# A change to a kernel

A Trainium2 kernel in Tile. Each change is traced through the code before it is run; then its result is given, and at the end why.

## The inputs

From the reference program:

~~~python
kernel_name = 'mk_hybrid_d1_jaxref_r4_37da21'
~~~

The reference program's inputs, by name, type and shape:

~~~text
L0_attn_a_x: float32 [2, 2048, 256]
L0_attn_a_Wqkv: float32 [256, 192]
L0_attn_a_Wout: float32 [64, 256]
L0_attn_a_bout: float32 [256]
L0_attn_b_Wq: float32 [256, 256]
L0_attn_b_bq: float32 [256]
L0_attn_b_Wk: float32 [256, 256]
L0_attn_b_bk: float32 [256]
L0_attn_b_Wv: float32 [256, 256]
L0_attn_b_bv: float32 [256]
L0_attn_b_Wo: float32 [256, 256]
L0_attn_b_bo: float32 [256]
L0_ffn_ln_gamma: float32 [256]
L0_ffn_ln_beta: float32 [256]
L0_ffn_abel_w: float32 [256, 256]
L0_ffn_abel_b: float32 [256]
L0_ffn_moe_gate_w: float32 [256, 8]
L0_ffn_moe_gate_b: float32 [8]
L0_ffn_ew1: float32 [8, 256, 512]
L0_ffn_eb1: float32 [8, 512]
L0_ffn_ew2: float32 [8, 512, 256]
L0_ffn_eb2: float32 [8, 256]
L0_ffn_gens: float32 [3, 256, 256]
L0_ffn_gc_w: float32 [512, 1]
L0_ffn_gc_b: float32 [1]
~~~

## The kernel

This version passes the check below. Parts that the changes do not touch are left out, as marked.

~~~python
import math
from contextlib import ExitStack
import numpy as np
import concourse.bass as bass
import concourse.tile as tile
from concourse import mybir
from concourse.bass import ds
from concourse.masks import make_identity, make_causal_mask, make_upper_triangular
F32 = mybir.dt.float32
F16 = mybir.dt.float16
BF16 = mybir.dt.bfloat16
I32 = mybir.dt.int32
# ... lines 13 to 19 left out
P = 128
NB = 2
SEQ = 2048
NT = SEQ // P
C = 256
NE = 8
HID = 512
NJ = 2 * NT + NE - 1
C1 = C + 1
ND = C + NE
# ... lines 30 to 33 left out
W = 2 * C + 8
DEEP = 3
ARENA = 8192
DEBUG = 1
SIG = 2.0 ** -(9 + LNXS)
# ... lines 39 to 45 stand in the diff
    DMA_LEAD, DMA_DONE, HWDGE, SLACK, TABLES, AHEAD = 1300.0, 1000.0, 500.0, 60.0, 1300.0, 2500.0
    def __init__(self, spacer):
        self.ops, self.writes, self.reads, self.direct, self.spacer = [], {}, {}, False, spacer
        self.n = 0
        self.free = dict.fromkeys(self.ENGS, 0.0)
# ... lines 51 to 56 stand in the diff
            return ap, 0, 1, [(0, 1)]
        esz = mybir.dt.size(ap.dtype)
        dims = [list(d) for d in ap.ap]
        off = ap.offset
        if ap.space == DRAM or ap.space == bass.MemoryType.DRAM:
            n = 1 + sum((k - 1) * abs(st) for st, k in dims)
            return ap.name, 0, 1, [(off * esz, (off + n) * esz)]
        ps, pn = dims[0]
# ... lines 65 to 69 left out
        for st, k in reversed(dims[1:]):
# ... lines 71 to 97 left out
    def add(self, eng, fn, outs, ins, cost, xfer=0.0, group=None, const=(), tables=None):
        if self.direct:
# ... lines 100 to 105 stand in the diff
        rins = [self.region(a) for a in ins]
        routs = [self.region(a) for a in outs]
# ... lines 108 to 111 left out
        for r in routs:
            ws, rs = self.writes.setdefault(r[0], []), self.reads.setdefault(r[0], [])
            for rec in (ws, rs):
                keep = []
                for q, w in rec:
                    if self.meet(r, q) and not (rec is ws and group is not None and group == w.group):
# ... lines 118 to 126 left out
        o.need = 0
# ... lines 128 to 135 left out
    def flush(self, until=None):
        free = self.free
        ready = {e: [] for e in self.ENGS}
# ... lines 139 to 144 left out
        while left:
# ... lines 146 to 162 left out
            cost = o.cost
# ... lines 164 to 204 left out
class Eng:
    def __init__(self, order, name, engine):
        self.o, self.n, self.e = order, name, engine
    def __getattr__(self, m):
        f = getattr(self.e, m)
        def call(*a, **k):
# ... lines 211 to 218 left out
            fn = next((x for x in a if isinstance(x, AF)), None) if self.n == "ACT" else None
            tables = "gelu" if fn in GELU else "exp" if fn in EXP else None
            cost, xfer = self.price(m, outs, ins)
            return self.o.add(self.n, lambda: f(*a, **k), outs, ins, cost, xfer, tables=tables)
        return call
    def price(self, m, outs, ins):
# ... lines 225 to 231 left out
        ps = any(x.space == PSUM for x in outs + ins)
        size = max(mybir.dt.size(x.dtype) for x in outs + ins)
        if "dma_start" in m:
            o = outs[0] if outs[0].space != DRAM else ins[0]
            b = nfree(o) * o.shape[0] * mybir.dt.size(o.dtype)
# ... lines 237 to 245 left out
        if m == "memset":
            return 20.0 + 0.5 * n, 0.0
# ... lines 248 to 253 stand in the diff
    def tile(self, shape, dt, tag=None, name=None, bufs=None):
        tag = tag or name
        n = 1
        for k in shape[1:]:
            n *= k
        w = n * mybir.dt.size(dt) // 4 if n * mybir.dt.size(dt) % 4 == 0 else n * mybir.dt.size(dt) // 4 + 1
        if tag not in self.bufs:
            self.bufs[tag] = [self.alloc(max(w, 8), f"{tag}_{i}") for i in range(bufs or self.n)]
            self.at[tag] = 0
# ... lines 263 to 275 stand in the diff
        ctx.enter_context(tc.manual_schedule())
        _build(ctx, tc, I, out, stop)
def _build(ctx, tc, I, out, stop):
# ... lines 279 to 281 left out
    cp = pool("const", 1)
    pp = pool("psum", 1, space=PSUM)
    dp = pool("dram", 1, space=DRAM)
    pad = cp.tile([P, 8], F32, name="pad")
    order = Order(lambda: nc.gpsimd.memset(pad[:, 0:1], 0.0))
    build.order = order
    V, S, G, T, Q = (
# ... lines 289 to 291 left out
    def fresh(w, name):
        return cp.tile([P, w], F32, name=name)
    AR = cp.tile([P, ARENA], F32, name="AR")
    ends = {"prep": 0, "work": 0}
    def cut(which):
        def alloc(w, name):
            w = (w + 7) // 8 * 8
            a = AR[:, ends[which] : ends[which] + w]
            ends[which] += w
            assert ends[which] <= ARENA, (which, name, ends)
# ... lines 302 to 308 stand in the diff
        if tag not in banks:
            banks[tag] = [[pp.tile([P, 512], F32, name=f"{tag}{i}") for i in range(bufs)], 0]
# ... lines 311 to 313 left out
    def bS():
        return bank("S", 4)
    def bX():
        return bank("X", 2)
    def bO():
        return bank("O", 2)
# ... lines 320 to 326 left out
    ident = cp.tile([P, P], F32, name="ident")
# ... lines 328 to 352 left out
    G.iota(iotaj_i, pattern=[[1, NJ]], base=0, channel_multiplier=0)
# ... lines 354 to 356 left out
    G.iota(idi, pattern=[[1, 2], [2 * P, NT]], base=1, channel_multiplier=2)
    offi = cp.tile([P, NJ], I32, name="offi")
    G.iota(offi, pattern=[[P, NJ]], base=2 * SEQ + 1, channel_multiplier=1)
# ... lines 360 to 374 left out
    def absmax(dst, src, e=V):
        e.tensor_reduce(dst, src, AX.XY if len(src.shape) == 3 else AX.X, ALU.max, apply_absolute_value=True)
    def maxima(cols, k):
        ps = bX()
# ... lines 379 to 390 left out
    def powers(dst, fields, k):
        b = sm.tile([1, k], I32, tag="pw", name="pw")
        V.tensor_scalar(b, fields, 23, None, ALU.logical_shift_left)
        ps = bX()
        T.matmul(ps[:, :k], onesr, b.bitcast(F32), start=True, stop=True)
        V.tensor_copy(dst, ps[:, :k])
# ... lines 397 to 402 left out
    def split(hi, lo, src, scale):
        S.activation(hi, src, AF.Copy, scale=scale)
        V.scalar_tensor_tensor(lo, src, scale, hi, ALU.mult, ALU.subtract)
    def mm3(ps, lhs, rhs, first=True, last=True):
# ... lines 407 to 413 left out
    def load_x(b):
        for q in range(4):
            Q.dma_start(
                X[b][:, 4 * q : 4 * q + 4, :], I["x"][b, 512 * q : 512 * (q + 1)].rearrange("(t p) c -> p t c", p=P)
            )
    for _ in range(3):
        xn = lp.tile([P, C], F32, tag="xn", name="xn", bufs=3)
        G.memset(xn[:, C - 1 : C], XS)
    mv = {}
    def stats(b, ts, key):
        if ts[0] == 0:
            mv[b] = sm.tile([P, NT, 2], F32, tag=f"mv{b}", name="mv", bufs=2)
        for t in ts:
            st = sm.tile([P, 6], F32, tag="st", name="st", bufs=3)
            V.bn_stats(st, X[b][:, t, :])
            V.bn_aggr(mv[b][:, t, :], st)
    def rows(xr, b, t, m, r):
        xn = lp.tile([P, C], F32, tag="xn", name="xn", bufs=3)
# ... lines 432 to 439 stand in the diff
            stats(b, ts, "a")
            r = sm.tile([P, grp], F32, tag="lnr", name="lnr")
            u = sm.tile([P, grp], F32, tag="lnu", name="lnu")
            V.tensor_scalar(u, mv[b][:, g0 : g0 + grp, 1], EPS, None, ALU.add)
            rsqrt(r, u, grp)
            V.tensor_scalar(r, r, XS, None, ALU.mult)
            for h in range(g0, g0 + grp, 2):
                xr = lp.tile([P, 2, 2 * C], F16, tag="xr", name="xr", bufs=2)
                for k in range(2):
                    rows(xr[:, k, :], b, h + k, mv[b][:, h + k, 0:1], r[:, h + k - g0 : h + k - g0 + 1])
                Q.dma_start_transpose(
                    XT[:, h : h + 2].rearrange("p a b c -> p (a b) c"), xr.rearrange("p a b -> p (a b)")
                )
# ... lines 453 to 469 stand in the diff
    wg = cp.tile([P, 2, 2, C], F16, name="wg")
    wv = cp.tile([P, 2, 2, C], F16, name="wv")
    gcw = cp.tile([P, 2 * C], F32, name="gcw")
    hgcb = cp.tile([P, 1], F32, name="hgcb")
    sc_kv = cp.tile([P, 2], F32, name="sc_kv")
    sc_d = cp.tile([P, 2], F32, name="sc_d")
    sc_1 = cp.tile([P, 3], F32, name="sc_1")
    sc_2 = cp.tile([P, 3], F32, name="sc_2")
    sc_c = cp.tile([P, 5], F32, name="sc_c")
    def bcast_row(dst, row, q=None):
        (q or G).dma_start(dst, row.to_broadcast([P, row.shape[-1]]))
    def col2(dst, vec, q=None):
# ... lines 482 to 485 left out
    bout = wp.tile([1, C], F32, name="bout")
    bdm = wp.tile([64, 64], F32, name="bdm")
    const(bdm, lambda: make_block_mask(nc, bdm), 700.0)
    hot = wp.tile([1, P], F32, name="hot")
    G.memset(hot, 0.0)
    G.memset(hot[:, P - 1 : P], 1.0)
    zt = wp.tile([P, W // 2], F32, name="zt")
    G.memset(zt, 0.0)
    gam = wp.tile([P, 2], F32, name="gam")
    bet = wp.tile([P, 2], F32, name="bet")
    g255 = wp.tile([P, 1], F32, name="g255")
    col2(gam, I["ln_gamma"])
# ... lines 498 to 506 stand in the diff
        Q.dma_start(bout, I["bout"].unsqueeze(0))
        V.tensor_tensor(f, f, bc(r, 1, 2), ALU.subtract)
        mx = sm.tile([P, 1], F32, tag="mxc", name="mxc")
        absmax(mx, f)
        scale_pair(sc_kv, mx)
        split(wkv[:, :, 0, :], wkv[:, :, 1, :], f, sc_kv[:, 0:1])
        w255 = wp.tile([64, 1], F32, tag="w255", name="w255")
        V.tensor_copy(w255, wqT[:, C - 1 : C])
        V.tensor_scalar(wqT, wqT, w255, None, ALU.subtract)
    def bias_row(dst, n, wf, b_row):
        ps = bX()
# ... lines 518 to 539 stand in the diff
        scale_pair(sc_d, mx)
        split(wd[:, :, 0, :], wd[:, :, 1, :], f, sc_d[:, 0:1])
        bcast_row(gcw, I["gc_wT"])
        G.dma_start(hgcb, I["gc_b"].unsqueeze(0).to_broadcast([P, 1]))
        V.tensor_scalar(hgcb, hgcb, 0.5, None, ALU.mult)
    ssq = wp.tile([P, 2, NE], F32, name="ssq")
    onec = wp.tile([P, 1], F32, name="onec")
    G.memset(onec, 1.0)
    def squares(dst, f):
        junk = wp.tile([P, 2, HID], BF16, name="junk")
        S.activation(junk, f, AF.Square, accum_out=dst)
# ... lines 551 to 572 stand in the diff
        V.tensor_scalar(wm, wm, 1, None, ALU.add)
        V.tensor_scalar(wm, wm, 23, None, ALU.logical_shift_left)
        q = sm.tile([1, 2], F32, tag="qw1", name="qw1")
        V.tensor_scalar(q[:, 0:1], mx[:, 1:2], 2.0, None, ALU.mult)
        V.scalar_tensor_tensor(q[:, 0:1], mx[:, 2:3], float(C), q[:, 0:1], ALU.mult, ALU.add)
        V.scalar_tensor_tensor(q[:, 0:1], q[:, 0:1], wm.bitcast(F32), mx[:, 3:4], ALU.mult, ALU.add)
        e1 = fields(q[:, 0:1], 1)
        f3 = sm.tile([1, 3], I32, tag="sf3", name="sf3")
        V.tensor_scalar(f3[:, 0:1], e1, -1, 268, ALU.mult, ALU.add)
# ... lines 582 to 600 stand in the diff
    x2c = x3 * (1 + s177) / 352
    x4c = (-271 + 29 * s177) / (315 * x3)
    x5c = 11 * (-1 + s177) / (1260 * x3)
    x6c = 11 * (-9 + s177) / (5040 * x3)
    x7c = (89 - s177) / (5040 * x3 * x3)
# ... lines 606 to 612 stand in the diff
            for k in range(2):
                T.matmul(ps[:, m * n : (m + 1) * n], lT[:, k, m * P : (m + 1) * P], r[:, k, :n], start=k == 0, stop=k == 1)
    def tr256(ps, src):
        for j in range(2):
            for i in range(2):
# ... lines 618 to 623 stand in the diff
            mm256(ps, YT[g], Y[g])
            V.scalar_tensor_tensor(Y[g], Y[g], 2.0, v2(ps), ALU.mult, ALU.add)
        for g in range(3):
            pt = bS()
            tr256(pt, Y[g])
            S.copy(YT[g], v2(pt))
    def load_gens():
# ... lines 631 to 646 stand in the diff
        for g in range(3):
            ps = bS()
            mm256(ps, YT[g], Y[g])
            V.tensor_reduce(cs[:, 1, g, :], v2(ps), AX.X, ALU.add, apply_absolute_value=True)
            S.copy(A2[g], v2(ps))
        for g in range(3):
            pt = bS()
            tr256(pt, A2[g])
            S.copy(ZT[g], v2(pt))
        mx2 = wp.tile([P, 2], F32, name="mx2")
# ... lines 657 to 671 left out
        def k(i):
            return coef[:, i : i + 1]
        for g in range(3):
            V.tensor_scalar(Z[g], Y[g], k(0), None, ALU.mult)
            V.scalar_tensor_tensor(Z[g], A2[g], k(2), Z[g], ALU.mult, ALU.add)
            ps = bS()
            mm256(ps, ZT[g], Z[g])
            S.activation(A4[g], v2(ps), AF.Copy, scale=k(6))
        for g in range(3):
            V.scalar_tensor_tensor(Z[g], A2[g], k(3), A4[g], ALU.mult, ALU.add)
# ... lines 682 to 690 stand in the diff
            V.tensor_scalar(Y[g], Y[g], c[:, 0:1], None, ALU.mult)
            V.scalar_tensor_tensor(Y[g], A2[g], k(5), Y[g], ALU.mult, ALU.add)
            V.tensor_tensor(Y[g], Y[g], v2(ps), ALU.add)
        for g in range(3):
            pt = bS()
            tr256(pt, Y[g])
            S.copy(YT[g], v2(pt))
            yield
        for _ in range(SQ):
            squarings()
            yield
        ends_expm.append(order.ops[-1])
    ends_expm = []
    def more():
        order.flush(until=ends_expm[0])
        order.direct = True
        n = nc.values_load(nI[0:1, 0:1], min_val=0, max_val=40)
        with tc.For_i(0, n, 1):
# ... lines 709 to 730 stand in the diff
        V.tensor_reduce(sw, ps[0:1, :NE], AX.X, ALU.max)
        ew = fields(sw, 1)
        root(ew)
        mm = wp.tile([P, 1], F32, name="mm")
        absmax(mm, Rx)
# ... lines 736 to 758 stand in the diff
        ps = bX()
# ... lines 760 to 766 stand in the diff
            if k < 2:
                V.tensor_tensor(bf, bf, b3[:, k, :], ALU.subtract)
            Q.dma_start(b2r[k * NE : (k + 1) * NE, :], b3[:, k, :])
        yield
# ... lines 771 to 780 stand in the diff
            for k in range(2):
                V.tensor_scalar(t[n][:, k, :], t[n][:, k, :], col[:, k, :], None, ALU.subtract)
# ... lines 783 to 789 stand in the diff
        ps = bX()
        for m in range(2):
            for k in range(2):
                T.matmul(
                    ps[:, m * C : (m + 1) * C], t["Wv"][:, k, m * P : (m + 1) * P], t["WoT"][:, k, :],
                    start=k == 0, stop=k == 1 and m == 0,
                )
            if m == 1:
                T.matmul(ps[:, C:], hot, bor, start=False, stop=True)
        V.tensor_copy(fv, v2(ps))
        absmax(mm[:, 0:1], fg)
        absmax(mm[:, 1:2], fv)
        e = exponents(mm, 2)
        f = sm.tile([1, 5], I32, tag="sf5", name="sf5")
        V.tensor_scalar(f[:, 0:2], e, -1, 268, ALU.mult, ALU.add)
        V.tensor_scalar(f[:, 2:3], e[:, 0:1], 5 + LNXS, None, ALU.subtract)
        V.tensor_scalar(f[:, 4:5], e[:, 1:2], -1, 259, ALU.mult, ALU.add)
        V.tensor_copy(f[:, 3:4], f[:, 2:3])
        powers(sc_c, f, 5)
        V.tensor_scalar(sc_c[:, 3:4], sc_c[:, 3:4], -1.0, None, ALU.mult)
        split(wg[:, :, 0, :], wg[:, :, 1, :], fg, sc_c[:, 0:1])
        split(wv[:, :, 0, :], wv[:, :, 1, :], fv, sc_c[:, 1:2])
    gw = {}
    def a_ctx(b, XT):
        ct = bO()
        for g in range(4):
# ... lines 816 to 822 left out
            s1 = wp.tile([P, 4, 8], F32, tag="ks", name="ks", bufs=2)
# ... lines 824 to 838 left out
        ps = bX()
# ... lines 840 to 854 left out
    def a_out(b, XT):
        gt, sc = gw[b]
        for t in range(NT):
            ps = bO()
            mm3(ps[:, :C], lambda a, c: XT[:, t, 2 * a + c, :], lambda a, c: gt[:, c, a, :])
            V.scalar_tensor_tensor(X[b][:, t, :], ps[:, :C], sc[:, 1:2], X[b][:, t, :], ALU.mult, ALU.add)
            yield
# ... lines 862 to 864 left out
    def clear(b):
        for q in range(0, NJ, 3):
            Q.dma_start(xs[b][q * P : (q + 3) * P, :].rearrange("(n p) c -> p n c", p=P), bc(zt, 1, 3))
    def clear_ids(b):
        for a in range(2):
            Q.dma_start(
                xs[b][:, a * (W // 2 - 2) : a * (W // 2 - 2) + 2].rearrange("(j p) w -> p j w", p=P),
                zid.to_broadcast([P, NJ, 2]), allow_slow_non_contiguous=True,
            )
    fs = {}
    def scatter(b, last, at, row):
        key = f"sc{b}{last}"
        def go():
            ins = nc.gpsimd.indirect_dma_start(
                out=xs[b].rearrange("r (q c) -> (r q) c", c=2),
                out_offset=bass.IndirectOffsetOnAxis(ap=at.bitcast(U32), axis=0), in_=row, in_offset=None,
            )
            tc.declare_no_dep(ins.ins, group=key, reason="the rows of a batch go to places of their own")
            tc.add_to_no_dep_group(key, ins.ins)
        order.add("POOL", go, [xs[b]], [at, row], 1040.0, 370.0, group=key)
    def put(b, key, y, at):
        def go():
            ins = nc.gpsimd.indirect_dma_start(
                out=ys[b], out_offset=bass.IndirectOffsetOnAxis(ap=at.bitcast(U32), axis=0), in_=y, in_offset=None
            )
            tc.declare_no_dep(ins.ins, group=key, reason="each pair of a batch has a row of its own, and so has each row without one")
            tc.add_to_no_dep_group(key, ins.ins)
# ... lines 892 to 902 stand in the diff
        for g0 in range(0, NT, grp):
            ts = range(g0, g0 + grp)
            stats(b, ts, "f")
            u = sm.tile([P, 2, grp], F32, tag="fu", name="fu")
            r = sm.tile([P, 2, grp], F32, tag="fr", name="fr")
            V.tensor_scalar(u[:, 0, :], mv[b][:, g0 : g0 + grp, 1], EPS, None, ALU.add)
            V.scalar_tensor_tensor(u[:, 1, :], u[:, 0, :], EPS, mv[b][:, g0 : g0 + grp, 1], ALU.mult, ALU.add)
            rsqrt(r.rearrange("p a b -> p (a b)"), u.rearrange("p a b -> p (a b)"), 2 * grp)
            V.tensor_scalar(r1[:, g0 : g0 + grp], r[:, 0, :], 1.0, None, ALU.add)
            V.scalar_tensor_tensor(
                mr[:, g0 : g0 + grp], mv[b][:, g0 : g0 + grp, 0], -1.0, r[:, 0, :], ALU.mult, ALU.mult
# ... lines 914 to 934 left out
        def rtile(tag, shape, dt=F32):
            return rt.tile(shape, dt, tag=tag, name=tag, bufs=1)
# ... lines 937 to 952 left out
        Mb = rtile("Mb", [P, NT + 1, NE], F16)
        V.memset(Mb[:, NT, :], 0.0)
        V.tensor_tensor(Mb[:, :NT, :], M[:, 0], M[:, 1], ALU.add)
        idw = rt.tile([P, 2, NT, 2], F32, tag="idw", name="idw", bufs=1)
        V.tensor_copy(idw[:, :, :, 0], idi)
        V.tensor_tensor(ii, m01[:, 1, :], m01[:, 0, :], ALU.subtract)
        S.activation(ii, ii, AF.Tanh, scale=0.5)
        V.tensor_scalar(idw[:, 0, :, 1], ii, -0.5, 0.5, ALU.mult, ALU.add)
        V.tensor_scalar(idw[:, 1, :, 1], ii, 0.5, 0.5, ALU.mult, ALU.add)
        V.tensor_scalar(idw[:, :, :, 1], idw[:, :, :, 1], sc_2[:, 1:2], None, ALU.mult)
        idp = idw.rearrange("p k (q a) w -> p k q a w", a=2)
        yield
        ps = bX()
        pr = ps[:, : (NT + 1) * NE].rearrange("p (t e) -> p t e", e=NE)
        T.matmul(pr, ltri, Mb, start=True, stop=False)
        for t in range(NT):
            T.matmul(pr[:, t + 1 :, :], ones16, bc(Mb[:, t, :], 1, NT - t), start=False, stop=t == NT - 1)
        ci = rtile("ci", [P, NE], I32)
# ... lines 971 to 1004 left out
    def f_pairs(b, wk):
# ... lines 1006 to 1008 left out
        idg = rt.tile([P, 2, NJ, 2], F32, tag="idg", name="idg", bufs=1)
        for a in range(2):
            Q.dma_start(
                idg[:, a],
                xs[b][:, a * (W // 2 - 2) : a * (W // 2 - 2) + 2].rearrange("(j p) w -> p j w", p=P),
                allow_slow_non_contiguous=True,
            )
        idc = rt.tile([P, NJ, 2], F32, tag="idc", name="idc")
        V.tensor_tensor(idc, idg[:, 0], idg[:, 1], ALU.add)
        no = rt.tile([P, NJ], F32, tag="no", name="no", bufs=1)
        V.tensor_scalar(no, idc[:, :, 0], 0.0, None, ALU.is_equal)
# ... lines 1020 to 1026 stand in the diff
        def load(j):
            n = min(2, NJ - j)
            x = wk.tile([P, 4, 2 * P], F16, tag="xq", name="xq", bufs=2)
            Q.dma_start_transpose(x[:, :, : n * P], xs[b].bitcast(F16)[j * P : (j + n) * P, 4 : 4 + 2 * C])
            for k in range(n):
                xt[j + k] = x[:, :, k * P : (k + 1) * P]
        def first(j):
# ... lines 1034 to 1036 left out
            def number():
                v[0] = nc.values_load(
                    ei[0:1, j : j + 1], engines=(PE,), min_val=0, max_val=NE - 1,
                    skip_runtime_bounds_check_because="a count of experts, clamped to the last one",
                )
            order.add("PE", number, [v[1]], [ei[0:1, j : j + 1]], 50.0)
            p1 = bS()
# ... lines 1044 to 1050 stand in the diff
            S.activation(h, p1, AF.Gelu, scale=sc_1[:, 1:2])
            hr = wk.tile([P, 2, HID], F16, tag="hr", name="hr", bufs=2)
            S.activation(hr[:, 0, :], h, AF.Copy, scale=sc_1[:, 2:3])
            V.scalar_tensor_tensor(hr[:, 1, :], h, sc_1[:, 2:3], hr[:, 0, :], ALU.mult, ALU.subtract)
            t = wk.tile([P, 2, 4, P], F16, tag="hT", name="hT", bufs=4)
            Q.dma_start_transpose(t.rearrange("p a b c -> p (a b) c"), hr.rearrange("p a b -> p (a b)"))
            hT[j] = t
        def second(j):
            v, t = ex.pop(j), hT.pop(j)
            p2 = bO()
# ... lines 1061 to 1079 left out
        for j in range(NJ + DEEP):
# ... lines 1081 to 1085 left out
                first(j)
            if len(yd) > 1:
# ... lines 1088 to 1098 stand in the diff
            g = sm.tile([P, 1], F32, tag="g", name="g", bufs=4)
            junk = yy[:, 0, :].bitcast(BF16)
            V.scalar_tensor_tensor(junk, ua.rearrange("p a c -> p (a c)"), 1.0, gcw, ALU.mult, ALU.mult, accum_out=g)
            S.activation(g, g, AF.Tanh, scale=0.5, bias=hgcb)
            V.tensor_scalar(g, g, 0.5, 0.5, ALU.mult, ALU.add)
            d = yy[:, 1, :]
            G.tensor_tensor(d, u, ab, ALU.subtract)
# ... lines 1106 to 1113 stand in the diff
            split(VV[:, t, 0, :], VV[:, t, 1, :], ps[:, :C], SIG)
            yield
        kap, nkap, sv = sc_c[:, 2:3], sc_c[:, 3:4], sc_c[:, 4:5]
        tts, st = {}, {}
        def proj(i):
            tt = wk.tile([P, 2, 2, 256], F16, tag="xq", name="tt", bufs=2)
            for m in range(2):
                ps = bX()
                mm3(
                    ps[:, :256], lambda a, c: wg[:, c, a, m * P : (m + 1) * P],
                    lambda a, c: XT[:, i : i + 2, 2 * a + c, :],
# ... lines 1125 to 1165 left out
        def values(i):
            ch, pTs, l = st.pop(i)
            po = bO()
            for q, (k, n) in enumerate(ch):
                pT = pTs[q]
                for s in range(n):
                    first, last = q == 0 and s == 0, q == len(ch) - 1 and s == n - 1
                    T.matmul(po[:, :C], pT[:, s, :], VV[:, k + s, 0, :], start=first, stop=False)
                    T.matmul(po[:, :C], pT[:, s, :], VV[:, k + s, 1, :], start=False, stop=False)
                    T.matmul(po[:, :C], pT[:, n + s, :], VV[:, k + s, 0, :], start=False, stop=last)
            V.scalar_tensor_tensor(X[b][:, i, :], po[:, :C], l, X[b][:, i, :], ALU.mult, ALU.add)
        proj(0)
        for i in range(NT + 1):
            if i % 2 == 0 and i + 2 < NT:
                proj(i + 2)
            if i:
                values(i - 1)
# ... lines 1183 to 1188 stand in the diff
    def dump():
        for b in range(NB):
            Q.dma_start(out[b].rearrange("(t p) c -> p t c", p=P), X[b])
    def weave(a, b, na=1, nb=1):
        live = [a, b]
        while live:
            for g, n in ((a, na), (b, nb)):
                if g in live:
                    for _ in range(n):
                        try:
                            next(g)
                        except StopIteration:
                            live.remove(g)
                            break
            if len(live) == 1:
                run(live[0])
                break
    def chain(*gs):
        for g in gs:
            if callable(g):
                g()
# ... lines 1210 to 1265 stand in the diff
    nc.gpsimd.affine_select(out=m3, in_=m3, pattern=[[-8, 8], [0, 8]], compare_op=ALU.is_ge, fill=0.0, base=0, channel_multiplier=1)
    nc.gpsimd.affine_select(out=m3, in_=m3, pattern=[[8, 8], [0, 8]], compare_op=ALU.is_ge, fill=0.0, base=7, channel_multiplier=-1)
def layout(inputs):
    a = {k: np.asarray(v) for k, v in inputs.items()}
    pa, pb, pf = "L0_attn_a_", "L0_attn_b_", "L0_ffn_"
    d = {"x": a[pa + "x"], "Wqkv": a[pa + "Wqkv"], "WqT": a[pa + "Wqkv"][:, :64].T, "Wout": a[pa + "Wout"], "bout": a[pa + "bout"]}
    for n in ("Wq", "Wk", "Wv", "bq", "bk", "bv", "bo"):
        d[n] = a[pb + n]
    d["WoT"] = a[pb + "Wo"].T
    for n in ("ln_gamma", "ln_beta", "abel_w", "abel_b", "moe_gate_w", "moe_gate_b", "ew1", "eb1", "gens", "gc_b"):
# ... lines 1276 to 1294 left out
~~~

## The check

Each version is built for the chip and then run in the instruction-level simulator with its race detector on. The run must end, and the outputs must be finite and agree with the reference within bounds. A version can fail by a data race, a semaphore race, a deadlock, NaN or inf, wrong values, a read of memory that it has not written, or a refusal by the build. The simulator fills memory that was never written with NaN and refuses most reads of bytes that still belong to an earlier tile. Tile gives a tile its slot at its first write; tiles of one tag take their slots in the order in which the code first writes them, while other ready work may be reordered; a deadlock over slots is found when the kernel is built.

## Change 1, to the kernel above

~~~diff
--- before.py
+++ after.py
@@ -39,7 +39,7 @@
 LNP = 14 * math.log(2.0)
 MAGIC = 0x5F3759DF
 class Op:
-    __slots__ = ("eng", "fn", "cost", "xfer", "idx", "group", "succs", "need", "est", "done", "set")
+    __slots__ = ("eng", "fn", "cost", "xfer", "idx", "group", "succs", "need", "est", "done", "set", "what")
 class Order:
     ENGS = ("PE", "ACT", "DVE", "POOL", "SP")
     LAT = {"PE": 200.0, "ACT": 145.0, "DVE": 140.0, "POOL": 120.0, "SP": 0.0}
@@ -51,6 +51,7 @@
         self.dma = self.hw = 0.0
         self.group = self.set = None
         self.made = []
+        self.what = ""
     @staticmethod
     def region(ap):
         if isinstance(ap, str):
@@ -100,6 +101,7 @@
             return fn()
         o = Op()
         o.eng, o.fn, o.cost, o.xfer, o.group, o.set = eng, fn, cost, xfer, group, tables
+        o.what = self.what
         o.idx, o.succs, o.est, o.done = self.n, [], 0.0, False
         self.n += 1
         preds = set()
@@ -248,6 +250,15 @@
         two = m in ("tensor_tensor", "scalar_tensor_tensor", "tensor_reduce", "bn_stats", "bn_aggr", "reciprocal")
         rate = 0.96 if two or ps else (1.92 if size == 4 else 3.84)
         return 68.0 + n / rate + 60.0 * ptr, 0.0
+def view(a, shape, dt=F32):
+    n = 1
+    for k in shape[1:]:
+        n *= k
+    a = a.bitcast(dt)[: shape[0], :n] if dt != F32 else a[: shape[0], :n]
+    if len(shape) > 2:
+        names = "abcd"[: len(shape) - 1]
+        a = a.rearrange(f"p ({' '.join(names)}) -> p {' '.join(names)}", **dict(zip(names, shape[1:])))
+    return a
 class Ring:
     def __init__(self, alloc, bufs=1):
         self.alloc, self.n, self.bufs, self.at = alloc, bufs, {}, {}
@@ -263,13 +274,7 @@
         b = self.bufs[tag]
         a = b[self.at[tag] % len(b)]
         self.at[tag] += 1
-        if dt != F32:
-            a = a.bitcast(dt)
-        a = a[: shape[0], :n]
-        if len(shape) > 2:
-            names = "abcd"[: len(shape) - 1]
-            a = a.rearrange(f"p ({' '.join(names)}) -> p {' '.join(names)}", **dict(zip(names, shape[1:])))
-        return a
+        return view(a, shape, dt)
 def build(tc, I, out, stop=None):
     ctx = ExitStack()
     with ctx:
@@ -302,7 +307,7 @@
             return a
         return alloc
     sm, lp, rt = Ring(fresh, 2), Ring(fresh, 2), Ring(fresh, 2)
-    big = Ring(lambda w, name: fresh(NT * (C + 2), name), 3)
+    slots = [fresh(NT * (C + 2), f"slot{i}") for i in range(3)]
     wp, wk = Ring(cut("prep")), Ring(cut("work"))
     banks = {}
     def bank(tag, bufs):
@@ -432,8 +437,8 @@
         V.tensor_scalar(xn[:, : C - 1], X[b][:, t, : C - 1], m, r, ALU.subtract, ALU.mult)
         S.copy(xr[:, :C], xn)
         G.tensor_tensor(xr[:, C:], xn, xr[:, :C], ALU.subtract)
-    def ln_xt(b, grp):
-        XT = big.tile([P, NT, 4, P], F16, tag="big", name="XT")
+    def ln_xt(b, grp, slot):
+        XT = view(slots[slot], [P, NT, 4, P], F16)
         yield XT
         for g0 in range(0, NT, grp):
             ts = range(g0, g0 + grp)
@@ -453,17 +458,21 @@
                 yield
     w1r = cp.tile([P, NE * HID * 2], F32, name="w1r")
     w2r = cp.tile([P, NE * 4 * C], F32, name="w2r")
-    w1 = w1r.bitcast(F16).rearrange("p (k h e c) -> p k h e c", k=2, h=2, e=NE)
+    w1f = w1r.rearrange("p (e k c) -> p e k c", e=NE, k=2)
+    w1 = w1r.bitcast(F16).rearrange("p (e k h c) -> p e k h c", e=NE, k=2, h=2)
     w2 = w2r.bitcast(F16).rearrange("p (k e h c) -> p k e h c", k=4, h=2, e=NE)
-    at1, at2 = [0], [0]
-    def carve(raw, at, n):
-        a = raw[:, at[0] : at[0] + n]
-        at[0] += n
+    at2 = [0]
+    def carve(n):
+        a = w2r[:, at2[0] : at2[0] + n]
+        at2[0] += n
         return a
-    def c1(k, n):
-        return carve(w1r, at1, k * n).rearrange("p (k c) -> p k c", k=k)
     def c2(k, n):
-        return carve(w2r, at2, k * n).rearrange("p (k c) -> p k c", k=k)
+        return carve(k * n).rearrange("p (k c) -> p k c", k=k)
+    ftb = [slots[2][:, 3 * 512 + 1024 * i : 3 * 512 + 1024 * (i + 1)].rearrange("p (k c) -> p k c", k=2) for i in range(2)]
+    fts = [0]
+    def ft():
+        fts[0] += 1
+        return ftb[fts[0] % 2]
     b2r = cp.tile([P, C], BF16, name="b2r")
     G.memset(b2r, 0.0)
     wd = cp.tile([P, 2, 2, ND], F16, name="wd")
@@ -498,9 +507,9 @@
     col2(bet, I["ln_beta"])
     G.dma_start(g255, I["ln_gamma"][C - 1 : C].unsqueeze(0).to_broadcast([P, 1]))
     def prep_kv():
-        f = c1(2, P)
+        f = wp.tile([P, 2, P], F32, name="fkv")
         Q.dma_start(f, I["Wqkv"][:, 64:192].rearrange("(k p) c -> p k c", p=P))
-        r = carve(w1r, at1, P)
+        r = carve(P)
         bcast_row(r, I["Wqkv"][C - 1 : C, 64:192])
         Q.dma_start(wqT, I["WqT"])
         Q.dma_start(wout, I["Wout"])
@@ -518,22 +527,22 @@
         for k in range(2):
             T.matmul(ps[0:1, :n], bet[:, k : k + 1], wf[:, k, :], start=k == 0, stop=k == 1)
         V.tensor_tensor(dst, ps[0:1, :n], b_row, ALU.add)
-    def fold_gamma(wf, n, r):
-        V.tensor_scalar(r, r, g255, None, ALU.mult)
+    def fold_gamma(dst, wf, r, gc, g2):
+        S.activation(r, r, AF.Copy, scale=g2)
         for k in range(2):
-            V.scalar_tensor_tensor(wf[:, k, :], wf[:, k, :], gam[:, k : k + 1], r, ALU.mult, ALU.subtract)
+            V.scalar_tensor_tensor(dst[:, k, :], wf[:, k, :], gc[:, k : k + 1], r, ALU.mult, ALU.subtract)
     def prep_dense():
-        f = c1(2, ND)
+        f = view(slots[2][:, 3584:], [P, 2, ND])
         Q.dma_start(f[:, :, :C], I["abel_w"].rearrange("(k p) c -> p k c", p=P))
         Q.dma_start(f[:, :, C:], I["moe_gate_w"].rearrange("(k p) c -> p k c", p=P))
-        r = carve(w1r, at1, ND)
+        r = carve(ND)
         bcast_row(r[:, :C], I["abel_w"][C - 1 : C, :])
         bcast_row(r[:, C:], I["moe_gate_w"][C - 1 : C, :])
-        br = carve(w1r, at1, ND)[0:1, :]
+        br = wp.tile([1, ND], F32, name="brd")
         Q.dma_start(br[:, :C], I["abel_b"].unsqueeze(0))
         Q.dma_start(br[:, C:], I["moe_gate_b"].unsqueeze(0))
         bias_row(br, ND, f, br)
-        fold_gamma(f, ND, r)
+        fold_gamma(f, f, r, gam, g255)
         Q.dma_start(f[P - 1 : P, 1, :], br)
         mx = sm.tile([P, 1], F32, tag="mxc", name="mxc")
         absmax(mx, f)
@@ -551,22 +560,27 @@
     def root(e):
         V.tensor_scalar(e, e, 127, None, ALU.add)
         V.tensor_scalar(e, e, 1, None, ALU.logical_shift_right)
-    def stage():
-        return big.tile([P, 4, 2, HID], F32, tag="big", name="STG")
-    def prep_w1_max(st):
+    eb1 = wp.tile([NE, HID], F32, name="eb1")
+    eye8 = wp.tile([P, NE, NE], F32, name="eye8")
+    G.memset(eye8, 0.0)
+    for e in range(NE):
+        G.memset(eye8[:, e, e : e + 1], 1.0)
+    be8 = wp.tile([P, 2, NE, NE], F32, name="be8")
+    def load_w1():
+        Q.dma_start(eb1, I["eb1"])
         for e in range(NE):
-            f = st[:, e % 4]
-            Q.dma_start(f, I["ew1"][e].rearrange("(k p) c -> p k c", p=P))
-            squares(ssq[:, 0, e : e + 1], f)
-            yield
+            Q.dma_start(w1f[:, e], I["ew1"][e].rearrange("(k p) c -> p k c", p=P))
+    def prep_w1_scale():
+        for k in range(2):
+            V.tensor_scalar(be8[:, k], eye8, bet[:, k : k + 1], None, ALU.mult)
+        for e in range(NE):
+            squares(ssq[:, 0, e : e + 1], w1f[:, e])
         m = wp.tile([P, 4], F32, name="mw1")
         V.memset(m, 0.0)
         V.tensor_reduce(m[:, 0:1], ssq[:, 0, :], AX.X, ALU.max)
         absmax(m[:, 1:2], gam)
         absmax(m[:, 2:3], bet)
-        eb = carve(w1r, at1, HID)[0:NE, :]
-        Q.dma_start(eb, I["eb1"])
-        absmax(m[0:NE, 3:4], eb)
+        absmax(m[0:NE, 3:4], eb1)
         mx = maxima(m, 4)
         wm = fields(mx[:, 0:1], 1)
         root(wm)
@@ -582,19 +596,29 @@
         V.tensor_scalar(f3[:, 1:2], e1, 14 + LNXS, None, ALU.subtract)
         V.tensor_scalar(f3[:, 2:3], e1, -1, 259, ALU.mult, ALU.add)
         powers(sc_1, f3, 3)
-    def prep_w1(st):
+    def prep_w1():
+        s1 = sc_1[:, 0:1]
+        gs = wp.tile([P, 2], F32, name="gs")
+        g2s = wp.tile([P, 1], F32, name="g2s")
+        V.tensor_scalar(gs, gam, s1, None, ALU.mult)
+        V.tensor_scalar(g2s, g255, s1, None, ALU.mult)
+        pb = bO()
         for e in range(NE):
-            f = st[:, e % 4]
-            Q.dma_start(f, I["ew1"][e].rearrange("(k p) c -> p k c", p=P))
+            for k in range(2):
+                T.matmul(pb[:NE, :], be8[:, k, e, :], w1f[:, e, k, :], start=e + k == 0, stop=e + k == NE)
+        V.tensor_tensor(eb1, pb[:NE, :], eb1, ALU.add)
+        b16 = wp.tile([NE, 2, HID], F16, tag="junk", name="b16")
+        split(b16[:, 0, :], b16[:, 1, :], eb1, sc_1[:NE, 0:1])
+        for e in range(NE):
             r = wp.tile([P, HID], F32, tag="w1r", name="w1r", bufs=2)
             bcast_row(r, I["ew1"][e, C - 1 : C, :])
-            br = wp.tile([1, HID], F32, tag="w1b", name="w1b", bufs=2)
-            Q.dma_start(br, I["eb1"][e : e + 1, :])
-            bias_row(br, HID, f, br)
-            fold_gamma(f, HID, r)
-            Q.dma_start(f[P - 1 : P, 1, :], br)
-            split(w1[:, :, 0, e, :], w1[:, :, 1, e, :], f, sc_1[:, 0:1])
+            f = ft()
+            fold_gamma(f, w1f[:, e], r, gs, g2s)
+            S.copy(w1[:, e, :, 0, :], f)
+            G.tensor_tensor(w1[:, e, :, 1, :], f, w1[:, e, :, 0, :], ALU.subtract)
             yield
+        for e in range(NE):
+            Q.dma_start(w1[P - 1 : P, e, 1], b16[e : e + 1])
     x3 = 2.0 / 3.0
     s177 = math.sqrt(177.0)
     x1c = x3 * (1 + s177) / 88
@@ -606,7 +630,6 @@
     y2c = (857 - 58 * s177) / 630
     Y = [c2(2, C) for g in range(3)]
     YT = [c2(2, C) for g in range(3)]
-    id2 = c1(2, C)
     Rx = wp.tile([P, 2, C], F32, name="Rx")
     def mm256(ps, lT, r, n=C):
         for m in range(2):
@@ -618,6 +641,8 @@
                 T.transpose(ps[:, j * C + i * P : j * C + (i + 1) * P], src[:, i, j * P : (j + 1) * P], ident)
     def v2(ps):
         return ps.rearrange("p (k c) -> p k c", k=2)
+    def diag(y):
+        return [y[:, k, k * P : (k + 1) * P] for k in range(2)]
     def squarings():
         for g in range(3):
             ps = bS()
@@ -631,16 +656,13 @@
         for g in range(3):
             Q.dma_start(Y[g], I["gens"][g].rearrange("(k p) c -> p k c", p=P))
             Q.dma_start(YT[g], I["gensT"][g].rearrange("(k p) c -> p k c", p=P))
-        V.memset(id2, 0.0)
-        for k in range(2):
-            V.tensor_copy(id2[:, k, k * P : (k + 1) * P], ident)
     nI = cp.tile([1, 2], I32, name="nI")
     coef = cp.tile([P, 8], F32, name="coef")
     for i, v in enumerate((x1c, x5c, x2c, x3, x6c, y2c, 1.0)):
         G.memset(coef[:, i : i + 1], v)
     def expm():
         A2, A4, Z = ([c2(2, C) for g in range(3)] for _ in range(3))
-        ZT = [c1(2, C) for g in range(3)]
+        ZT = [slots[2][:, 512 * g : 512 * (g + 1)].rearrange("p (k c) -> p k c", k=2) for g in range(3)]
         cs = wp.tile([P, 2, 3, 2], F32, name="cs")
         for g in range(3):
             V.tensor_reduce(cs[:, 0, g, :], Y[g], AX.X, ALU.add, apply_absolute_value=True)
@@ -682,9 +704,10 @@
             pt = bS()
             tr256(pt, Z[g])
             S.copy(ZT[g], v2(pt))
-            V.tensor_scalar(Z[g], id2, x4c, None, ALU.mult)
-            V.scalar_tensor_tensor(Z[g], Y[g], k(1), Z[g], ALU.mult, ALU.add)
+            V.tensor_scalar(Z[g], Y[g], k(1), None, ALU.mult)
             V.scalar_tensor_tensor(Z[g], A2[g], k(4), Z[g], ALU.mult, ALU.add)
+            for d in diag(Z[g]):
+                V.scalar_tensor_tensor(d, ident, x4c, d, ALU.mult, ALU.add)
             V.scalar_tensor_tensor(Z[g], A4[g], x7c, Z[g], ALU.mult, ALU.add)
             ps = bS()
             mm256(ps, ZT[g], Z[g])
@@ -709,22 +732,24 @@
             squarings()
         order.direct = False
     def product():
-        V.tensor_tensor(YT[0], YT[0], id2, ALU.add)
-        V.tensor_tensor(YT[1], YT[1], id2, ALU.add)
-        V.tensor_tensor(Y[2], Y[2], id2, ALU.add)
+        for y in (Y[2], YT[1], YT[0]):
+            for d in diag(y):
+                V.tensor_tensor(d, d, ident, ALU.add)
         ps = bS()
         mm256(ps, YT[1], Y[2])
         V.tensor_copy(Y[1], v2(ps))
         ps = bS()
         mm256(ps, YT[0], Y[1])
         V.tensor_copy(Rx, v2(ps))
-    def prep_w2_max(st):
+    def load_w2(e):
+        f = ft()
+        Q.dma_start(f, I["ew2T"][e].rearrange("(k p) c -> p k c", p=P))
+        return f
+    def prep_w2_squares():
         for e in range(NE):
-            f = st[:, e % 4]
-            Q.dma_start(f, I["ew2T"][e].rearrange("(k p) c -> p k c", p=P))
-            squares(ssq[:, 1, e : e + 1], f)
+            squares(ssq[:, 1, e : e + 1], load_w2(e))
             yield
-    def prep_w2(st):
+    def prep_w2():
         ps = bX()
         T.matmul(ps[0:1, :NE], onec, ssq[:, 1, :], start=True, stop=True)
         sw = sm.tile([1, 1], F32, tag="sw", name="sw")
@@ -736,23 +761,26 @@
         er = exponents(mm, 1)
         es = sm.tile([1, 1], I32, tag="es", name="es")
         V.tensor_tensor(es, ew, er, ALU.add)
-        f3 = sm.tile([1, 3], I32, tag="sf3", name="sf3")
+        f3 = sm.tile([1, 2], I32, tag="sf3", name="sf3")
         V.tensor_scalar(f3[:, 0:1], es, -1, 390, ALU.mult, ALU.add)
         V.tensor_scalar(f3[:, 1:2], es, 136, None, ALU.subtract)
-        V.tensor_copy(f3[:, 2:3], f3[:, 0:1])
-        powers(sc_2, f3, 3)
+        powers(sc_2[:, 0:2], f3, 2)
         is2 = sm.tile([P, 1], F32, tag="is2", name="is2")
         V.reciprocal(is2, sc_1[:, 2:3])
         V.tensor_tensor(sc_2[:, 1:2], sc_2[:, 1:2], is2, ALU.mult)
-        V.tensor_tensor(sc_2[:, 2:3], sc_2[:, 2:3], sc_1[:, 2:3], ALU.mult)
+        V.tensor_scalar(Rx, Rx, sc_2[:, 0:1], None, ALU.mult)
         for e in range(NE):
-            f = st[:, e % 4]
-            Q.dma_start(f, I["ew2T"][e].rearrange("(k p) c -> p k c", p=P))
-            for j in range(4):
+            f = load_w2(e)
+            for j in range(0, 4, 2):
                 ps = bS()
-                for k in range(2):
-                    T.matmul(ps[:, :C], f[:, k, j * P : (j + 1) * P], Rx[:, k, :], start=k == 0, stop=k == 1)
-                split(w2[:, j, e, 0, :], w2[:, j, e, 1, :], ps[:, :C], sc_2[:, 0:1])
+                for i in range(2):
+                    for k in range(2):
+                        T.matmul(
+                            ps[:, i * C : (i + 1) * C], f[:, k, (j + i) * P : (j + i + 1) * P], Rx[:, k, :],
+                            start=k == 0, stop=k == 1,
+                        )
+                S.copy(w2[:, j : j + 2, e, 0, :], v2(ps))
+                V.tensor_tensor(w2[:, j : j + 2, e, 1, :], v2(ps), w2[:, j : j + 2, e, 0, :], ALU.subtract)
                 yield
         eb = wp.tile([P, 2, NE], F32, name="eb")
         Q.dma_start(eb, I["eb2T"].rearrange("(k p) c -> p k c", p=P))
@@ -760,7 +788,7 @@
         for k in range(2):
             T.matmul(ps[:NE, :C], eb[:, k, :], Rx[:, k, :], start=k == 0, stop=k == 1)
         bf = wp.tile([NE, C], F32, name="bf")
-        V.tensor_scalar(bf, ps[:NE, :C], sc_2[:NE, 2:3], None, ALU.mult)
+        V.tensor_scalar(bf, ps[:NE, :C], sc_1[:NE, 2:3], None, ALU.mult)
         b3 = wp.tile([NE, 3, C], BF16, name="b3")
         for k in range(3):
             V.tensor_copy(b3[:, k, :], bf)
@@ -771,10 +799,10 @@
     def prep_attn():
         t = {}
         for i, n in enumerate(("Wq", "Wk", "Wv", "WoT")):
-            t[n] = c1(2, C)
+            t[n] = view(slots[2][:, 512 * i : 512 * (i + 1)], [P, 2, C])
             Q.dma_start(t[n], I[n].rearrange("(k p) c -> p k c", p=P))
         col = wp.tile([P, 2, 1], F32, name="wcol")
-        bor = wp.tile([1, C], F32, name="bor")
+        bor = view(slots[2][:, 3072:], [1, C])
         Q.dma_start(bor, I["bo"].unsqueeze(0))
         for n, bn in (("Wq", "bq"), ("Wk", "bk"), ("Wv", "bv")):
             V.tensor_copy(col, t[n][:, :, C - 1 : C])
@@ -783,7 +811,7 @@
             G.dma_start(t[n][:, :, C - 1], I[bn].rearrange("(k p) -> p k", p=P), allow_slow_non_contiguous=True)
         V.tensor_scalar(t["Wq"], t["Wq"], 1.0 / 16.0, None, ALU.mult)
         mm = wp.tile([P, 2], F32, name="mma")
-        fg, fv = c1(2, C), c1(2, C)
+        fg, fv = (view(slots[2][:, 512 * i : 512 * (i + 1)], [P, 2, C]) for i in (4, 5))
         ps = bX()
         mm256(ps, t["Wq"], t["Wk"])
         V.tensor_copy(fg, v2(ps))
@@ -892,11 +920,11 @@
         order.add("POOL", go, [ys[b]], [at, y], 1040.0, 370.0, group=key)
     def dyn(ps, lhs, rhs, w, v, n, **k):
         order.add("PE", lambda: nc.tensor.matmul(ps, lhs(), rhs(), **k), [ps], [v[1]] + w[1:], max(27.0, n / 2.4) + 1.0, const=w[:1])
-    def f_pre(b, wk, grp, last):
+    def f_pre(b, slot, grp, last):
         s = {}
         fs[b] = s
-        XR = big.tile([P, NT // 2, 2 * W - 8], F16, tag="big", name="XR")
-        XW = XR.bitcast(F32)
+        XW = view(slots[slot], [P, NT // 2, W - 4])
+        XR = XW.bitcast(F16)
         lg = rt.tile([P, NT, NE], F32, tag="lg", name="lg", bufs=1)
         r1 = rt.tile([P, NT], F32, tag="r1", name="r1", bufs=1)
         mr = rt.tile([P, NT], F32, tag="mr", name="mr", bufs=1)
@@ -1020,7 +1048,7 @@
         V.tensor_tensor(no, no, offi, ALU.mult)
         to = rt.tile([P, NJ], I32, tag="to", name="to")
         V.scalar_tensor_tensor(to, no, -1.0, idc[:, :, 0], ALU.add, ALU.add)
-        w1x = w1.rearrange("p k h e c -> p k h (e c)")
+        w1x = w1r.bitcast(F16)
         w2x = w2.rearrange("p k e h c -> p k (e h c)")
         selx = sel.rearrange("p e c -> p (e c)")
         xt, ex, hT, yd = {}, {}, {}, []
@@ -1044,7 +1072,7 @@
             for n, (c, a, d) in enumerate((c, a, d) for c in range(2) for a, d in ((0, 0), (0, 1), (1, 0))):
                 xc = x[:, 2 * a + c, :]
                 dyn(
-                    p1, lambda xc=xc: xc, lambda c=c, d=d: w1x[:, c, d, ds(v[0] * HID, HID)], [w1r, xc], v, HID,
+                    p1, lambda xc=xc: xc, lambda o=(2 * c + d) * HID: w1x[:, o : o + 28 * HID + HID][:, ds(v[0] * (4 * HID), HID)], [w1r, xc], v, HID,
                     start=n == 0, stop=n == 5,
                 )
             h = wk.tile([P, HID], F32, tag="h", name="h", bufs=2)
@@ -1088,11 +1116,11 @@
                 store()
             yield
         store()
-    def f_comb(b, wk):
+    def f_comb(b, slot):
+        sets = view(slots[slot], [P, 4, 4, C])
         for t in range(NT):
-            yy = wk.tile([P, 2, C], F32, tag="yy", name="yy", bufs=2)
+            yy, ua = sets[:, t % 4, 0:2, :], sets[:, t % 4, 2:4, :]
             Q.dma_start(yy, ys[b][2 * t * P : 2 * (t + 1) * P, :].rearrange("(p k) c -> p k c", k=2))
-            ua = wk.tile([P, 2, C], F32, tag="ua", name="ua", bufs=2)
             ab, u = ua[:, 0, :], ua[:, 1, :]
             Q.dma_start(ab, abd[b][t * P : (t + 1) * P, :])
             G.tensor_tensor(u, yy[:, 0, :], yy[:, 1, :], ALU.add)
@@ -1106,8 +1134,8 @@
             xb = X[b][:, t, :]
             V.scalar_tensor_tensor(xb, d, g, xb, ALU.mult, ALU.add)
             yield
-    def c_main(b, XT, wk):
-        VV = big.tile([P, NT, 2, C], F16, tag="big", name="VV")
+    def c_main(b, XT, wk, slot):
+        VV = view(slots[slot], [P, NT, 2, C], F16)
         for t in range(NT):
             ps = bO()
             mm3(ps[:, :C], lambda a, c: XT[:, t, 2 * a + c, :], lambda a, c: wv[:, c, a, :])
@@ -1183,6 +1211,8 @@
             if i < NT:
                 scores(i)
             yield
+    def mark(name):
+        order.marks.append((order.n, name))
     def run(g):
         for _ in g:
             pass
@@ -1210,56 +1240,65 @@
                 yield
             else:
                 yield from g
-    load_gens()
-    load_x(0)
-    prep_kv()
-    load_x(1)
-    XA = []
-    gl = []
+    def attn(b, s1, s2):
+        g = ln_xt(b, 4, s1)
+        XT = next(g)
+        yield from g
+        yield from c_main(b, XT, wk, s2)
+    def named(name, g):
+        while True:
+            order.what = name
+            try:
+                v = next(g) if hasattr(g, "__next__") else g()
+            except StopIteration:
+                return
+            yield v
+            if not hasattr(g, "__next__"):
+                return
+    def do(name, g):
+        run(named(name, g))
+    XA, gl = [], []
     for b in range(NB):
-        g = ln_xt(b, 4)
+        g = ln_xt(b, 4, b)
         XA.append(next(g))
         gl.append(g)
-    st = stage()
-    run(expm())
-    run(chain(gl[0], gl[1], prep_w1_max(st)))
-    run(a_ctx(0, XA[0]))
-    prep_dense()
-    run(a_ctx(1, XA[1]))
-    prep_attn()
-    clear(0)
-    more()
-    product()
-    weave(a_out(0, XA[0]), prep_w2_max(st), 2, 1)
-    weave(chain(a_out(1, XA[1]), prep_w2(st)), f_pre(0, None, 4, 0), 2, 1)
-    clear(1)
-    run(prep_w1(st))
-    def attn(b):
-        g = ln_xt(b, 4)
-        XT = next(g)
-        yield from g
-        yield "ready"
-        yield from c_main(b, XT, wk)
-    def until(g, mark):
-        for v in g:
-            yield
-            if v == mark:
-                return
-    weave(f_pairs(0, wk), f_pre(1, None, 4, 0), 1, 1)
-    weave(f_pairs(1, wk), f_comb(0, wk), 2, 1)
-    clear_ids(0)
-    clear_ids(1)
-    c0, c1 = attn(0), attn(1)
-    weave(f_comb(1, wk), c0)
+    do("gens", load_gens)
+    do("loadx", lambda: load_x(0))
+    do("expm", expm())
+    do("kv", prep_kv)
+    do("ln0", gl[0])
+    do("ctx0", a_ctx(0, XA[0]))
+    do("loadx", lambda: load_x(1))
+    do("dense", prep_dense)
+    do("ln1", gl[1])
+    do("ctx1", a_ctx(1, XA[1]))
+    do("loadw1", load_w1)
+    do("w1scale", prep_w1_scale)
+    do("out0", a_out(0, XA[0]))
+    do("w2sq", prep_w2_squares())
+    do("w1", prep_w1())
+    do("clear", lambda: clear(0))
+    do("pre0", f_pre(0, 0, 4, 0))
+    do("out1", a_out(1, XA[1]))
+    do("more", more)
+    do("product", product)
+    do("w2", prep_w2())
+    do("attnw", prep_attn)
+    do("clear", lambda: clear(1))
+    weave(named("pairs0", f_pairs(0, wk)), named("pre1", f_pre(1, 1, 4, 0)), 1, 1)
+    weave(named("pairs1", f_pairs(1, wk)), named("comb0", f_comb(0, 0)), 2, 1)
+    do("clear", lambda: (clear_ids(0), clear_ids(1)))
+    c0, c1 = named("c0", attn(0, 1, 2)), named("c1", attn(1, 0, 1))
+    weave(named("comb1", f_comb(1, 0)), c0)
     run(c0)
-    weave(c1, f_pre(0, None, 4, 1))
-    weave(f_pairs(0, wk), f_pre(1, None, 4, 1), 1, 1)
-    weave(f_pairs(1, wk), f_comb(0, wk), 2, 1)
-    run(f_comb(1, wk))
-    dump()
+    weave(c1, named("pre0", f_pre(0, 2, 4, 1)))
+    weave(named("pairs0", f_pairs(0, wk)), named("pre1", f_pre(1, 0, 4, 1)), 1, 1)
+    weave(named("pairs1", f_pairs(1, wk)), named("comb0", f_comb(0, 1)), 2, 1)
+    do("comb1", f_comb(1, 2))
+    do("dump", dump)
     order.flush()
     if DEBUG: print("predicted", order.free, order.dma)
-    if DEBUG: print("ends", ends, "cp", {k: v for r in (sm,lp,rt,big) for k,v in ((t, sum(x.shape[1] for x in b)*4) for t,b in r.bufs.items())})
+    if DEBUG: print("ends", ends, at2)
 def make_block_mask(nc, m):
     nc.gpsimd.memset(m, 0.125)
     m3 = m.rearrange("p (h d) -> p h d", h=8)
~~~

### Trace

1. Hunks in order.
 - `Op`/`Order` gain a label `what`.
 - `view` replaces the tail of `Ring.tile`.
 - The ring `big` becomes three fixed `slots` of NT*(C+2) = 4128 words.
 - `ln_xt`, `f_pre`, `f_comb` and `c_main` take a slot number.
 - `w1` is laid out by expert. Staging moves into `w1r` itself, `w2r` and slot 2 (`ftb`).
 - `fold_gamma` gets a destination and runs partly on ScalarE.
 - `prep_w1_scale` and `prep_w1` fold all biases with 16 matmuls into one `bO` bank.
 - `id2` goes; `diag` with `ident` takes its place.
 - `prep_w2` prescales `Rx`, and `sc_2` loses its third column.
 - The expert weight operand is indexed with stride 4*HID.
 - The driver list is rewritten with `do`/`named`, which reorders the phases.

2. Do the views fit 4128 words? `XT` is 16*4*128 = 8192 F16 = 4096 words. `XW` is 8*(520-4) = 4128 words, and its bitcast gives a row of 1032 F16 = 2W-8, as before. `VV` is 16*2*256 F16 = 4096 words. `sets` is 4*4*256 = 4096. `prep_dense` starts at 3584 and takes 528, ending at 4112. `ftb` covers 1536..2560 and 2560..3584, just past `ZT` (0..1536) and just short of `prep_dense`. All fit.

3. Does `w2r` hold its carves? `Y` and `YT` take 6*512 = 3072; `A2`, `A4`, `Z` take 4608, giving 7680; `prep_kv` 128 gives 7808; `prep_dense` 264 gives 8072, against 8192. `prep_w2` writes `w2` only after `product` has moved the result to `Rx`, so `Y` is dead by then.

4. Is the in-place `w1` right? `w1f[:, e]` is 2*512 F32 = 1024 words; `w1[:, e]` is 2*2*512 F16, the same 1024 words. For e = 0, `fold_gamma(f, w1f[:, e], ...)` reads both halves into `f` before `S.copy(w1[:, e, :, 0, :], f)` overwrites them. The bias matmuls read all eight experts earlier. Closed by writing through `ft()`.

5. Are the bias accumulation flags right? `start=e + k == 0` holds for (0,0) only; `stop=e + k == NE` holds for (7,1) only. The group stays in one bank with M = 8, N = 512. `be8[:, k, e, :]` has its one nonzero column at e, so row e gets expert e's sum. Row 255 of `f` is gamma255*w255 minus the same, and the last DMA replaces it with `b16[e : e + 1]`, of shape [1,2,512] on both sides.

6. Does the runtime index stay inside `w1x`? Offset o = (2c+d)*512, at most 1536; the window is 29*512 = 14848, so the end is 16384, the F16 length of `w1r`. With v = 7, 7*2048+512 = 14848. Order (k,h) in `w1` matches (c,d). Closed.

7. `mark` names `order.marks`, which no printed line creates. No printed line calls `mark`, so the attribute is never looked up. `named` on a plain function calls it once, yields and returns.

8. Slots across the driver. XA[0] and XA[1] take 0 and 1. `pre0` takes 0 after `out0`; `pre1` takes 1 after `out1`. `comb0` takes 0, `comb1` 0, c0 has 1 and 2, c1 has 0 and 1, the second `pre0` has 2, the second `pre1` 0 after c1, then `comb0` 1 and `comb1` 2. No two live users share one.

9. Now the moved reads: which values does each phase need from an earlier one? `kv` before `ctx0`, `dense` before `pre0`, `w1scale` before `w1` all hold. `w2` divides by `sc_1[:, 2:3]`, set in `w1scale`. `attnw` precedes c0. What of `sc_2`?

10. `prep_w2` is the only printed writer: `powers(sc_2[:, 0:2], f3, 2)` followed by the product with `is2`. The tile comes from `sc_2 = cp.tile([P, 3], F32, name="sc_2")`, with no memset on it. A reader stands in the routing part after `rtile`, in the body of `f_pre`: `V.tensor_scalar(idw[:, :, :, 1], idw[:, :, :, 1], sc_2[:, 1:2], None, ALU.mult)`. It is not under the `last` flag.

11. In the earlier driver: `weave(chain(a_out(1, XA[1]), prep_w2(st)), f_pre(0, None, 4, 0), 2, 1)`. `a_out` yields 16 times, two per turn, so `prep_w2` begins about turn nine and its scale lines are recorded before its first yield. Whether `f_pre` reaches `idw` later than that depends on yields in left-out lines, but such an order is at least open there.

12. In the new driver: `do("pre0", f_pre(0, 0, 4, 0))`, then `out1`, `more`, `product`, and only then `do("w2", prep_w2())`. `do` is `run(named(...))`, which exhausts the generator. Hence every operation of the first `f_pre`, the `idw` multiply included, is recorded before any write of `sc_2`.

13. Can the list scheduler put the write first? `Order.add` builds edges from recorded order: the reader is entered in `reads`, and the later `powers` write looks through `(ws, rs)` and takes the reader as a predecessor. Reordering therefore keeps read before write; the edge makes the wrong order certain. `more` flushes only up to the end of `expm` and changes nothing in this pair.

14. What does the read meet? A constant tile that nobody has written, so it has no content and, by the slot rule, not even its first write yet. If the access goes through, the bytes are NaN, and the weights `idw[..., 1]` for batch 0 carry that into the rows and the output. The read itself comes before any such output.

15. Other places. `diag` views are [P,128] F32, and `ident` is F32 [P,128]. In `f_comb`, `junk` lies in `yy[:, 0, :]` while the inputs are `ua`, so they are disjoint. `b16` shares the tag "junk" with the square scratch; both are 512 words, and region tracking orders them. For the `prep` arena the total cannot be formed.

16. Weighing: layout, flags and indices hold. The first batch's routing reads `sc_2[:, 1:2]` before its only writer on every schedule. The forecast is a read of never-written memory; a NaN report is the same fault seen later. The residual doubt is a writer of `sc_2` in left-out lines.

Verdict before the run: it reads memory that it has not written, or goes out of bounds (chance of passing: 5 in 100).

### Result

The version read memory that it had not written, or went out of bounds.

~~~text
RuntimeError: Attempt to read data for sbuf tensor sc_2_102 (id: 43) accessed memory that's uninitialized
~~~

## Trying a fix

Steps 10 to 14 found this fault. In the message `sc_2_102` is the tile `sc_2`, uninitialized at the `idw` multiply of `do("pre0", ...)`; 102 and 43 are labels. The repair records that phase after its scale's writer, `prep_w2`, leaving the other phases in the new order.

~~~diff
--- before.py
+++ after.py
@@ -1279,9 +1279,9 @@
     do("w1", prep_w1())
     do("clear", lambda: clear(0))
-    do("pre0", f_pre(0, 0, 4, 0))
     do("out1", a_out(1, XA[1]))
     do("more", more)
     do("product", product)
     do("w2", prep_w2())
+    do("pre0", f_pre(0, 0, 4, 0))
     do("attnw", prep_attn)
     do("clear", lambda: clear(1))
~~~

The write of `sc_2[:, 0:2]` is now recorded before the `idw` multiply, so the list scheduler keeps that order. `pre0` still follows `clear(0)` and `out0` and precedes `pairs0`; slot 0 has no other user in between, and no tile is added. The remaining risk is a second fault hidden until now, in the staging or the expert weights, whose left-out parts cannot be checked. Chance of passing: 77 in 100.

The patched version was refused by the build.

~~~text
NotImplementedError: out of registers and spilling not implemented
Failure during register allocation:
No available registers for PE_tmp_load_ei_1_957_2952
Allocatable registers: 54
  Neighbor PE_tmp_load_ei_1_957_2949 is using register Some(61)
  Neighbor PE_tmp_load_ei_1_957_2946 is using register Some(60)
  Neighbor PE_tmp_load_ei_1_957_2942 is using register Some(59)
  Neighbor PE_tmp_load_ei_1_957_2939 is using register Some(58)
  Neighbor PE_tmp_load_ei_1_957_2936 is using register Some(57)
  Neighbor PE_tmp_load_ei_1_957_2933 is using register Some(56)
  Neighbor PE_tmp_load_ei_1_957_2930 is using register Some(55)
  Neighbor PE_tmp_load_ei_1_957_2927 is using register Some(54)
  ... and 1624 more neighbors
Computing register values again before their reads did not free enough registers.
This may help: set nc.disable_value_cache = True before tracing the kernel and leave it set.
[cut]
~~~

### A second try, on top of the first

The read of `sc_2` no longer shows: the first cause stands, but its order brought out a second fault. The message, cut at its end, finds no PE register among 54 for a load from `ei`, with 8 neighbors named and 1624 more. `number` waits only for `ei`, so one `f_pairs` can issue all NJ = 2*16+8-1 = 39 loads before its matmuls, and two batches 78, each value held until `second`. With `pre0` late, the two batches' loads likely bunch. The `nc.disable_value_cache` hint would not shorten these lives. Making `number` also wait for `x`, which the next matmuls read, ties it to the two-buffer `xq` tag, at most four experts ahead. The left-out lines of `first` likely bind `x` before it. `first` holds the only printed `number`.

~~~diff
--- before.py
+++ after.py
@@ -1068,5 +1068,5 @@
                     skip_runtime_bounds_check_because="a count of experts, clamped to the last one",
                 )
-            order.add("PE", number, [v[1]], [ei[0:1, j : j + 1]], 50.0)
+            order.add("PE", number, [v[1]], [ei[0:1, j : j + 1], x[:, 0, :]], 50.0)
             p1 = bS()
             for n, (c, a, d) in enumerate((c, a, d) for c in range(2) for a, d in ((0, 0), (0, 1), (1, 0))):
~~~

A load can now be placed only after its own `x` is transposed. The `xq` buffers hold four pairs and `hT` another four, so roughly eight numbers should be live, far below 54 registers, in every batch. The new edge runs from an operation recorded earlier, so it closes no cycle. Doubts are register pressure from the derived offsets and a value fault that only the simulator would show. Chance of passing: 70 in 100.

The patched version passed the check.

The pass confirms that `idw` now reads a written `sc_2` and that the registers suffice; no run tested the `x` edge alone, nor the patched version on a chip. The driver move cures the read but over-orders: no part of the first `pre0` can precede the loop of `more`. The refusal after the first try came from the build, before any read was simulated, so only the last run tested the read of `sc_2`. "four experts ahead" and "four pairs" should both read four row blocks `j`, and "roughly eight" leaves out the blocks that stand in the `p1` banks, in `h` or in `hr`. The 8 + 1624 = 1632 neighbors exceed the 4 * 39 = 156 numbers of the four `f_pairs`, so the message counts more than one entry per number. That the `nc.disable_value_cache` hint would not help was not run. The bunched loads and the place where `x` is bound were guessed from left-out lines.

## Why change 1 failed

The deciding rule is the message's: a read needs an earlier write, and `Order` takes its edges from recorded order. Before the change, `weave(chain(a_out(1, XA[1]), prep_w2(st)), f_pre(0, None, 4, 0), 2, 1)` protected the line: the 16 yields of `a_out`, two a turn, put the scale write in turn nine. That `f_pre` reached `idw` later is inferred from the pass.

The second rule is the build's: a value loaded into a register holds it until its last use unless it can be computed again, and nothing is spilled. `number` was ordered only after its count. The version with the early `pre0` built, so the moved phase brought this fault out; the edge on `x` ties each load to a block already at hand.

By the code a chip would be harmed too: the first batch's weights would be multiplied by leftover bytes (not run).

The trace in hindsight. Step 12 decided it, with step 10 naming the only printed writer and step 13 keeping read before write.

Step 1 is false in "`sc_2` loses its third column": step 10 quotes the unchanged `cp.tile([P, 3], F32, name="sc_2")`, so the tile keeps three columns and only the write and use of the third go.

The numbers of steps 3 and 6 recount: 8072 of 8192 words, and 16384.

Step 10's "in the body of `f_pre`" rests on left-out lines before `rtile`, and step 13 on unprinted parts of `add` and `flush`. The result settles step 16's doubt about an unseen earlier writer of `sc_2`. No step weighed how many registers the loads of `number` hold; the first try met that limit, and the patched version passed.

To carry over. When the phases of a driver are recorded in another order, list for each tile that one phase writes and another reads its writers and readers, and check that each read is still recorded after the write it needs; edges built from recorded order will not repair a reversed pair. When a phase is then moved, check also how long the register values loaded after it stay live.
